# Initialisation of the attention buffers on the Pool engine, and the L1 attention pipeline that uses them

A Trainium2 kernel in raw Bass, reviewed for correctness before it was run.

## The reference

~~~python
import numpy as np
import jax
import jax.numpy as jnp
def _softmax(x, axis=-1):
    return jax.nn.softmax(x, axis=axis)
def _gelu(x):
    return jax.nn.gelu(x, approximate=True)
def _silu(x):
    return jax.nn.silu(x)
def _sigmoid(x):
    return jax.nn.sigmoid(x)
def _layernorm(x, axis=-1, eps=1e-05):
    m = jnp.mean(x, axis=axis, keepdims=True)
    v = jnp.var(x, axis=axis, keepdims=True)
    return (x - m) / jnp.sqrt(v + eps)
def _scatter_add(tgt, idx, src, axis=0):
    return tgt.at[idx].add(src)
def _segment_sum(src, seg, n):
    return jax.ops.segment_sum(src, seg, n)
kernel_name = 'mk_macaron_d2_jaxref_r8_bb349e'
def setup_inputs(seed: int=0):
    np.random.seed(seed)
    _w = jnp.asarray
    def _L0_attn_setup():
        import jax, jax.numpy as jnp
        import numpy as np
        import math
        IN_DIM = 128
        LATENT_DIM = 32
        OUT_DIM = 128
        def _kaiming(key, fan_out, fan_in):
            std = math.sqrt(2.0 / fan_in)
            return jax.random.normal(key, (fan_out, fan_in), dtype=jnp.float32) * std
        key = jax.random.key(seed)
        kx, kt, kp, kg = jax.random.split(key, 4)
        x = jax.random.normal(kx, (8, 512, IN_DIM), dtype=jnp.float32)
        W_theta = _kaiming(kt, LATENT_DIM, IN_DIM)
        W_phi = _kaiming(kp, LATENT_DIM, IN_DIM)
        W_g = _kaiming(kg, OUT_DIM, IN_DIM)
        return {'x': x, 'W_theta': W_theta, 'W_phi': W_phi, 'W_g': W_g}
    _L0_attn_in = _L0_attn_setup()
    def _L0_ffn_setup():
        import jax, jax.numpy as jnp
        import numpy as np
        D_IN, D_HID = (128, 512)
        def _ternary(key, shape):
            return jax.random.randint(key, shape, -1, 2).astype(jnp.float32)
        def _tlin(x, w, s):
            return jnp.einsum('bsi,oi->bso', x, w) * s
        key = jax.random.key(seed)
        ks = jax.random.split(key, 12)
        inv = lambda fan: 1.0 / np.sqrt(fan).astype(np.float32)
        return {'x': jax.random.normal(ks[0], (4, 256, D_IN), dtype=jnp.float32), 'w1_w': _ternary(ks[1], (D_HID, D_IN)), 'w1_s': jax.random.uniform(ks[2], (D_HID,), dtype=jnp.float32) * inv(D_IN), 'w2_w': _ternary(ks[3], (D_HID, D_IN)), 'w2_s': jax.random.uniform(ks[4], (D_HID,), dtype=jnp.float32) * inv(D_IN), 'h1_w': _ternary(ks[5], (D_HID, D_HID)), 'h1_s': jax.random.uniform(ks[6], (D_HID,), dtype=jnp.float32) * inv(D_HID), 'h2_w': _ternary(ks[7], (D_HID, D_HID)), 'h2_s': jax.random.uniform(ks[8], (D_HID,), dtype=jnp.float32) * inv(D_HID), 'w3_w': _ternary(ks[9], (D_IN, D_HID)), 'w3_s': jax.random.uniform(ks[10], (D_IN,), dtype=jnp.float32) * inv(D_HID)}
    _L0_ffn_in = _L0_ffn_setup()
    def _L1_attn_setup():
        import jax, jax.numpy as jnp
        import numpy as np
        NUM_HEADS = 16
        THETA = 10000.0
        def _rope(x, theta):
            S, d_k = (x.shape[1], x.shape[-1])
            k = jnp.arange(d_k // 2, dtype=jnp.float32)
            inv_freq = theta ** (-2.0 * k / d_k)
            ang = jnp.arange(S, dtype=jnp.float32)[:, None] * inv_freq
            cos = jnp.cos(ang)[None, :, None, :]
            sin = jnp.sin(ang)[None, :, None, :]
            x_even = x[..., 0::2]
            x_odd = x[..., 1::2]
            y_even = cos * x_even - sin * x_odd
            y_odd = sin * x_even + cos * x_odd
            y = jnp.stack([y_even, y_odd], axis=-1)
            return y.reshape(x.shape)
        key = jax.random.key(seed)
        ks = jax.random.split(key, 5)
        B, S, D = (2, 256, 128)
        std = 1.0 / np.sqrt(D)
        return {'in_features': jax.random.normal(ks[0], (B, S, D), dtype=jnp.float32), 'W_Q': jax.random.normal(ks[1], (D, D), dtype=jnp.float32) * std, 'W_K': jax.random.normal(ks[2], (D, D), dtype=jnp.float32) * std, 'W_V': jax.random.normal(ks[3], (D, D), dtype=jnp.float32) * std, 'W_O': jax.random.normal(ks[4], (D, D), dtype=jnp.float32) * std}
    _L1_attn_in = _L1_attn_setup()
    def _L1_ffn_setup():
        import jax, jax.numpy as jnp
        import numpy as np
        B, L, H = (8, 256, 128)
        E, K, R = (8, 2, 64)
        def _gates(cls_tok, Wr):
            logits = cls_tok @ Wr.T
            top_vals, top_idx = jax.lax.top_k(logits, K)
            neg_inf = jnp.full_like(logits, -jnp.inf)
            rows = jnp.arange(logits.shape[0])[:, None]
            masked = neg_inf.at[rows, top_idx].set(top_vals)
            return jax.nn.softmax(masked, axis=-1)
        key = jax.random.key(seed)
        k1, k2, k3, k4 = jax.random.split(key, 4)
        x = jax.random.normal(k1, (B, L, H), dtype=jnp.float32)
        Wr = jax.random.normal(k2, (E, H), dtype=jnp.float32) * (1.0 / np.sqrt(H))
        A = jax.random.normal(k3, (E, R, H), dtype=jnp.float32) * (1.0 / np.sqrt(H))
        Bw = jax.random.normal(k4, (E, H, R), dtype=jnp.float32) * (1.0 / np.sqrt(R))
        return {'x': x, 'Wr': Wr, 'A': A, 'Bw': Bw}
    _L1_ffn_in = _L1_ffn_setup()
    _d = {'L0_attn_x': _L0_attn_in['x'], 'L0_attn_W_theta': _L0_attn_in['W_theta'], 'L0_attn_W_phi': _L0_attn_in['W_phi'], 'L0_attn_W_g': _L0_attn_in['W_g'], 'L0_ffn_w1_w': _L0_ffn_in['w1_w'], 'L0_ffn_w1_s': _L0_ffn_in['w1_s'], 'L0_ffn_w2_w': _L0_ffn_in['w2_w'], 'L0_ffn_w2_s': _L0_ffn_in['w2_s'], 'L0_ffn_h1_w': _L0_ffn_in['h1_w'], 'L0_ffn_h1_s': _L0_ffn_in['h1_s'], 'L0_ffn_h2_w': _L0_ffn_in['h2_w'], 'L0_ffn_h2_s': _L0_ffn_in['h2_s'], 'L0_ffn_w3_w': _L0_ffn_in['w3_w'], 'L0_ffn_w3_s': _L0_ffn_in['w3_s'], 'L1_attn_W_Q': _L1_attn_in['W_Q'], 'L1_attn_W_K': _L1_attn_in['W_K'], 'L1_attn_W_V': _L1_attn_in['W_V'], 'L1_attn_W_O': _L1_attn_in['W_O'], 'L1_ffn_Wr': _L1_ffn_in['Wr'], 'L1_ffn_A': _L1_ffn_in['A'], 'L1_ffn_Bw': _L1_ffn_in['Bw']}
    _x0 = _d['L0_attn_x']
    _d['L0_attn_x'] = jax.random.normal(jax.random.fold_in(jax.random.key(seed), 1), (16, 256, 128), dtype=_x0.dtype)
    del _x0
    return _d
def reference(L0_attn_x, L0_attn_W_theta, L0_attn_W_phi, L0_attn_W_g, L0_ffn_w1_w, L0_ffn_w1_s, L0_ffn_w2_w, L0_ffn_w2_s, L0_ffn_h1_w, L0_ffn_h1_s, L0_ffn_h2_w, L0_ffn_h2_s, L0_ffn_w3_w, L0_ffn_w3_s, L1_attn_W_Q, L1_attn_W_K, L1_attn_W_V, L1_attn_W_O, L1_ffn_Wr, L1_ffn_A, L1_ffn_Bw):
    def _L0_attn_ref(x, W_theta, W_phi, W_g):
        import jax, jax.numpy as jnp
        import numpy as np
        import math
        IN_DIM = 128
        LATENT_DIM = 32
        OUT_DIM = 128
        def _kaiming(key, fan_out, fan_in):
            std = math.sqrt(2.0 / fan_in)
            return jax.random.normal(key, (fan_out, fan_in), dtype=jnp.float32) * std
        theta_x = jnp.einsum('bnf,lf->bnl', x, W_theta)
        phi_x = jnp.einsum('bnf,lf->bnl', x, W_phi)
        fun_g_x = jnp.einsum('bnf,of->bno', x, W_g)
        scale = 1.0 / math.sqrt(IN_DIM)
        att = jnp.einsum('bnl,bml->bnm', theta_x, phi_x) * scale
        return jnp.einsum('bnm,bmo->bno', att, fun_g_x)
    def _L0_ffn_ref(x, w1_w, w1_s, w2_w, w2_s, h1_w, h1_s, h2_w, h2_s, w3_w, w3_s):
        import jax, jax.numpy as jnp
        import numpy as np
        D_IN, D_HID = (128, 512)
        def _ternary(key, shape):
            return jax.random.randint(key, shape, -1, 2).astype(jnp.float32)
        def _tlin(x, w, s):
            return jnp.einsum('bsi,oi->bso', x, w) * s
        h = jax.nn.silu(_tlin(x, w1_w, w1_s)) * _tlin(x, w2_w, w2_s)
        h = jax.nn.gelu(_tlin(h, h1_w, h1_s), approximate=False)
        h = jax.nn.gelu(_tlin(h, h2_w, h2_s), approximate=False)
        return _tlin(h, w3_w, w3_s)
    def _L1_attn_ref(in_features, W_Q, W_K, W_V, W_O):
        import jax, jax.numpy as jnp
        import numpy as np
        NUM_HEADS = 16
        THETA = 10000.0
        def _rope(x, theta):
            S, d_k = (x.shape[1], x.shape[-1])
            k = jnp.arange(d_k // 2, dtype=jnp.float32)
            inv_freq = theta ** (-2.0 * k / d_k)
            ang = jnp.arange(S, dtype=jnp.float32)[:, None] * inv_freq
            cos = jnp.cos(ang)[None, :, None, :]
            sin = jnp.sin(ang)[None, :, None, :]
            x_even = x[..., 0::2]
            x_odd = x[..., 1::2]
            y_even = cos * x_even - sin * x_odd
            y_odd = sin * x_even + cos * x_odd
            y = jnp.stack([y_even, y_odd], axis=-1)
            return y.reshape(x.shape)
        B, S, D = in_features.shape
        H = NUM_HEADS
        d_k = D // H
        scale = 1.0 / np.sqrt(np.float32(d_k))
        q = jnp.einsum('kd,bsd->bsk', W_Q, in_features).reshape(B, S, H, d_k)
        k = jnp.einsum('kd,bsd->bsk', W_K, in_features).reshape(B, S, H, d_k)
        v = jnp.einsum('vd,bsd->bsv', W_V, in_features).reshape(B, S, H, d_k)
        q = _rope(q, THETA)
        k = _rope(k, THETA)
        q = q.transpose(0, 2, 1, 3)
        k = k.transpose(0, 2, 1, 3)
        v = v.transpose(0, 2, 1, 3)
        scores = jnp.einsum('bhqd,bhkd->bhqk', q, k) * scale
        causal = jnp.tril(jnp.ones((S, S), dtype=bool))
        scores = jnp.where(causal[None, None], scores, -jnp.inf)
        attn = jax.nn.softmax(scores, axis=-1)
        out = jnp.einsum('bhqk,bhkd->bhqd', attn, v)
        out = out.transpose(0, 2, 1, 3).reshape(B, S, D)
        return jnp.einsum('dv,bsv->bsd', W_O, out)
    def _L1_ffn_ref(x, Wr, A, Bw):
        import jax, jax.numpy as jnp
        import numpy as np
        B, L, H = (8, 256, 128)
        E, K, R = (8, 2, 64)
        def _gates(cls_tok, Wr):
            logits = cls_tok @ Wr.T
            top_vals, top_idx = jax.lax.top_k(logits, K)
            neg_inf = jnp.full_like(logits, -jnp.inf)
            rows = jnp.arange(logits.shape[0])[:, None]
            masked = neg_inf.at[rows, top_idx].set(top_vals)
            return jax.nn.softmax(masked, axis=-1)
        gates = _gates(x[:, 0, :], Wr)
        mid = jnp.einsum('blh,erh->belr', x, A)
        expert_out = jnp.einsum('belr,ehr->belh', mid, Bw)
        weighted = jnp.einsum('be,belh->blh', gates, expert_out)
        return x + weighted
    x = L0_attn_x
    x = x + 0.5 * _L0_ffn_ref(_layernorm(x, axis=-1), L0_ffn_w1_w, L0_ffn_w1_s, L0_ffn_w2_w, L0_ffn_w2_s, L0_ffn_h1_w, L0_ffn_h1_s, L0_ffn_h2_w, L0_ffn_h2_s, L0_ffn_w3_w, L0_ffn_w3_s)
    x = x + _L0_attn_ref(_layernorm(x, axis=-1), L0_attn_W_theta, L0_attn_W_phi, L0_attn_W_g)
    x = x + 0.5 * _L0_ffn_ref(_layernorm(x, axis=-1), L0_ffn_w1_w, L0_ffn_w1_s, L0_ffn_w2_w, L0_ffn_w2_s, L0_ffn_h1_w, L0_ffn_h1_s, L0_ffn_h2_w, L0_ffn_h2_s, L0_ffn_w3_w, L0_ffn_w3_s)
    x = x + 0.5 * _L1_ffn_ref(_layernorm(x, axis=-1), L1_ffn_Wr, L1_ffn_A, L1_ffn_Bw)
    x = x + _L1_attn_ref(_layernorm(x, axis=-1), L1_attn_W_Q, L1_attn_W_K, L1_attn_W_V, L1_attn_W_O)
    x = x + 0.5 * _L1_ffn_ref(_layernorm(x, axis=-1), L1_ffn_Wr, L1_ffn_A, L1_ffn_Bw)
    return x
_drawn_inputs = setup_inputs
def setup_inputs(seed=0):
    import zlib
    import numpy as np
    out = dict(_drawn_inputs(seed))
    spreads = {}
    factors = {}
    for name, (base, spread) in spreads.items():
        noise = np.random.default_rng([zlib.crc32(name.encode()), seed]).standard_normal(out[name].shape)
        drawn = base * np.exp(spread * noise) if base else spread * noise
        out[name] = jnp.asarray(drawn.astype(out[name].dtype))
    for name, factor in factors.items():
        out[name] = (out[name] * factor).astype(out[name].dtype)
    return out
~~~

## The kernel before

This version failed with a data race:

~~~text
RaceCondition: Serialization hazard (Pool instruction with Q7 core 6 writing SBUF partitions 96-111 then Pool instruction with Q7 core 0 writing SBUF partitions 96-111): the earlier instruction is Pool instruction #300 and engine Pool is only synchronized with Pool instructions through #291 when the current instruction issues; two Q7 cores both reading, or both writing, the same 16 SBUF partitions at the same time can corrupt data and hang the Pool engine (seen on trn2 hardware). Make the Pool engine wait for the earlier instruction's completion before it issues the current one.
Earlier instruction:
I-10170 :  PL Memset out=[dt.float32@QS0_set:[[4096, 128], [1, 4096]]] mode=Const constant=0  update:S[s_pool]++1
Current instruction:
I-10171 :  PL Memset out=[dt.float32@KS0_set+98304:[[1024, 32], [1, 1024]]] mode=Const constant=1065353216  update:S[s_pool]++1
~~~

~~~python
from contextlib import ExitStack
from types import CellType, FunctionType
import numpy as np
import concourse.bass as bass
from concourse import mybir
F32 = mybir.dt.float32
F32R = mybir.dt.float32r
BF16 = mybir.dt.bfloat16
ALU = mybir.AluOpType
ACT = mybir.ActivationFunctionType
AX = mybir.AxisListType.X
NB = 16
S = 256
D = 128
HID = 512
NC = 8
TC = 512
NH = 16
DK = 8
EPS = 1e-5
NEG = -1.0e30
LEAD = 7
def bound(fn):
    cells = tuple(CellType(c.cell_contents) for c in fn.__closure__ or ())
    return FunctionType(fn.__code__, fn.__globals__, fn.__name__, fn.__defaults__, cells)
class Tok:
    def __init__(self, sem, val):
        self.sem, self.val = sem, val
class Queue:
    def __init__(self, sem):
        self.sem, self.n, self.ops = sem, 0, []
    def put(self, fn, waits=(), lo=False, inc=True):
        tok = None
        if inc:
            self.n += 1
            tok = Tok(self.sem, self.n)
        self.ops.append((bound(fn), [w for w in waits if w is not None], inc, lo))
        return tok
    def play(self, eng, lo=True):
        seen = {}
        for fn, waits, inc, is_lo in self.ops:
            for w in waits:
                if seen.get(id(w.sem), 0) < w.val:
                    eng.wait_ge(w.sem, w.val)
                    seen[id(w.sem)] = w.val
            if is_lo and not lo:
                continue
            ins = fn(eng)
            if inc:
                ins.then_inc(self.sem, 1)
class Ring:
    def __init__(self, n):
        self.n, self.i, self.free = n, -1, [[] for _ in range(n)]
    def take(self):
        self.i += 1
        return self.i % self.n, self.free[self.i % self.n]
def staggered(tasks, lag):
    live, n, tick = [], 0, 0
    tasks = list(tasks)
    while n < len(tasks) or live:
        if n < len(tasks) and tick % lag == 0:
            live.append(tasks[n])
            n += 1
        for t in list(live):
            if next(t, "end") == "end":
                live.remove(t)
        tick += 1
def build(nc, I, out):
    with ExitStack() as ctx:
        def sb(name, shape, dt=F32):
            return ctx.enter_context(nc.sbuf_tensor(name, shape, dt))
        def sem(name):
            return ctx.enter_context(nc.semaphore(name))
        X = sb("X", [128, 32, D])
        IDN = sb("IDN", [128, 128])
        HIDN = sb("HIDN", [128, 128])
        IDB = sb("IDB", [128, 128], BF16)
        MKB = sb("MKB", [128, 512], BF16)
        SC = sb("SC", [128, 17])
        TH = sb("TH", [128, 32])
        PG = sb("PG", [128, 160])
        WR = sb("WR", [128, 8])
        AE = sb("AE", [128, 4, 128])
        BT = sb("BT", [128, 4, 128])
        WQ = sb("WQ", [128, 5, 128])
        WO = sb("WO", [128, 128])
        TRI = sb("TRI", [128, 8, 8])
        MHALF = sb("MHALF", [128, 4])
        ST = sb("ST", [128, 2, 4, 6])
        MV = sb("MV", [128, 2, 4, 2])
        VE = sb("VE", [128, 2, 4])
        RS = sb("RS", [128, 2, 4])
        XN = sb("XN", [128, 2, 4, 128])
        XT = sb("XT", [128, 2, TC])
        LG = sb("LG", [128, 2, 2, 8])
        CP = sb("CP", [128, 2, 8, 8])
        CQ = sb("CQ", [128, 2, 8, 8])
        RK = sb("RK", [128, 2, 8])
        SM = sb("SM", [128, 4, 2, 8])
        MXS = sb("MXS", [128, 8])
        GS = sb("GS", [128, 2, 2, 4])
        GA = sb("GA", [128, 8, 128])
        WB = sb("WB", [128, 2, 2, 128])
        early = ExitStack()
        def se(name, shape, dt=F32):
            return early.enter_context(nc.sbuf_tensor(name, shape, dt))
        W5 = se("W5", [128, 5632])
        WH = se("WH", [128, 5632], F32R)
        WL = se("WL", [128, 5632], F32R)
        sems = {n: sem("s_" + n) for n in ("pe", "act", "dve", "pool", "sp")}
        pe, act, dve, pool, sp = (Queue(sems[n]) for n in ("pe", "act", "dve", "pool", "sp"))
        PSA = ctx.enter_context(nc.psum_tensor("PSA", [128, 8, 512], F32))
        def bank(i):
            return PSA[:, i, :]
        def dma(q, out_ap, in_ap, s, waits=()):
            def f(e):
                e.dma_start(out_ap, in_ap).then_inc(s, 16)
            q.ops.append((bound(f), [w for w in waits if w is not None], False, False))
        s_w = [sem(f"s_w{i}") for i in range(6)]
        s_x = [sem(f"s_x{i}") for i in range(NC)]
        xin = I["x"].rearrange("b (c p) d -> p (b c) d", p=128)
        xout = out.rearrange("b (c p) d -> p (b c) d", p=128)
        dma(sp, X[:, 0:4, :], xin[:, 0:4, :], s_x[0])
        dma(sp, IDN[:, :], I["ident"], s_w[0])
        dma(sp, W5[:, 0:1024], I["w5"][:, 0:1024], s_w[1])
        dma(sp, SC[:, :], I["sc"], s_w[0])
        dma(sp, MHALF[:, :], I["mhalf"], s_w[0])
        t_x = [Tok(s_x[c], 16) for c in range(NC)]
        t_w0 = Tok(s_w[0], 48)
        t_w1 = Tok(s_w[1], 16)
        dma(sp, W5[:, 1024:3072], I["w5"][:, 1024:3072], s_w[2])
        dma(sp, X[:, 4:8, :], xin[:, 4:8, :], s_x[1])
        dma(sp, W5[:, 3072:5632], I["w5"][:, 3072:5632], s_w[3])
        t_w2, t_w3 = Tok(s_w[2], 16), Tok(s_w[3], 16)
        for c in range(2, NC):
            dma(sp, X[:, 4 * c:4 * c + 4, :], xin[:, 4 * c:4 * c + 4, :], s_x[c])
        n4 = 0
        for dst, src in ((TH[:, :], "th"), (PG[:, :], "pg"), (WR[:, :], "wr"), (AE[:, :, :], "ae"), (BT[:, :, :], "bt"),
                         (WQ[:, :, :], "wq"), (WO[:, :], "wo"), (TRI[:, :, :], "tri"), (HIDN[:, :], "hident")):
            dma(sp, dst, I[src], s_w[4])
            n4 += 16
        t_w4 = Tok(s_w[4], n4)
        t_c = pool.put(lambda e: e.memset(MKB[:, :], 0.0))
        t_c = pool.put(lambda e: e.affine_select(
            out=MKB[:, :].rearrange("p (v k) -> p v k", v=4), in_=MKB[:, :].rearrange("p (v k) -> p v k", v=4),
            compare_op=ALU.is_ge, fill=NEG, base=0, pattern=[[0, 4], [-1, 128]], channel_multiplier=1), [t_c])
        t_ib = pool.put(lambda e: e.tensor_copy(IDB[:, :], IDN[:, :]), [t_w0])
        t_wh, t_wl = {}, {}
        parts = [(0, 1024, t_w1), (1024, 3072, t_w2), (3072, 5632, t_w3)]
        def split_weights(k):
            a, b, t = parts[k]
            t_wh[k] = pool.put(lambda e: e.tensor_copy(WH[:, a:b], W5[:, a:b]), [t])
            t_wl[k] = dve.put(lambda e: e.tensor_tensor(WL[:, a:b], W5[:, a:b], WH[:, a:b], ALU.subtract), [t_wh[k]])
        for k in range(3):
            split_weights(k)
        t_X = list(t_x)
        lnr = Ring(2)
        xtr = Ring(2)
        def layer_norm(c):
            i, free = lnr.take()
            for j in range(4):
                t = dve.put(lambda e, j=j: e.bn_stats(ST[:, i, j, :], X[:, 4 * c + j, :]), [t_X[c]] + free)
            for j in range(4):
                ta = dve.put(lambda e, j=j: e.bn_aggr(MV[:, i, j, :], ST[:, i, j, :]), [t])
            tv = dve.put(lambda e: e.tensor_scalar(VE[:, i, :], MV[:, i, :, 1], EPS, None, ALU.add), [ta])
            tr = pool.put(lambda e: e.tensor_tensor(RS[:, i, :], VE[:, i, :], MHALF[:, :], ALU.pow), [tv, t_w0])
            for j in range(4):
                tn = dve.put(lambda e, j=j: e.tensor_scalar(XN[:, i, j, :], X[:, 4 * c + j, :], MV[:, i, j, 0:1],
                                                            RS[:, i, j:j + 1], ALU.subtract, ALU.mult), [tr])
            return i, tn
        def transposes(i, tn, b, free):
            for j in range(4):
                t = pe.put(lambda e, j=j: e.transpose(PSA[:, b, 128 * j:128 * j + 128], XN[:, i, j, :], IDN[:, :]),
                           [tn, t_w0] + free)
            lnr.free[i] = [t]
            return t
        pr = Ring(8)
        NT = 2
        fb = []
        for n in range(NT):
            fb.append({k: se(f"{k}{n}", [128, w * TC], F32R)
                       for k, w in (("xh", 1), ("xl", 1), ("ah", 4), ("al", 4), ("bh", 4), ("bl", 4))})
            fb[n]["y"] = se(f"y{n}", [128, TC])
        gbuf = [se(f"g{n}", [128, TC]) for n in range(2)]
        hbuf = [se(f"h{n}", [128, TC]) for n in range(3)]
        fr = Ring(NT)
        gr = Ring(2)
        hr = Ring(3)
        ffn_last = []
        def split(h, th, hi, lo, free):
            ta = pool.put(lambda e: e.tensor_copy(hi, h), [th] + free)
            tb = dve.put(lambda e: e.tensor_tensor(lo, h, hi, ALU.subtract), [ta])
            return tb
        def ffn(c):
            f, ffree = fr.take()
            B = fb[f]
            i, tn = layer_norm(c)
            yield
            b, free = pr.take()
            tt = transposes(i, tn, b, free)
            th = act.put(lambda e: e.activation(B["xh"][:, :], bank(b), ACT.Copy), [tt] + ffree)
            tl = dve.put(lambda e: e.tensor_tensor(B["xl"][:, :], bank(b), B["xh"][:, :], ALU.subtract), [th])
            pr.free[b] = [tl]
            yield
            def group(o, wcol, hi, lo, kn, waits):
                n = 2 * kn
                for k in range(kn):
                    c0, m = wcol(k), hi(k)
                    pe.put(lambda e, k=k, c0=c0: e.matmul(o, WH[:, c0:c0 + 128], m, start=(k == 0), stop=False),
                           waits, inc=False)
                    pe.put(lambda e, k=k, c0=c0: e.matmul(o, WL[:, c0:c0 + 128], m, start=False, stop=False),
                           [], lo=True, inc=False)
                for k in range(kn):
                    c0, m = wcol(k), lo(k)
                    if k < kn - 1:
                        pe.put(lambda e, k=k, c0=c0: e.matmul(o, WH[:, c0:c0 + 128], m, start=False,
                                                              stop=False), inc=False)
                    else:
                        t = pe.put(lambda e, k=k, c0=c0: e.matmul(o, WH[:, c0:c0 + 128], m, start=False,
                                                                  stop=True))
                return t
            for j in range(4):
                b1, free1 = pr.take()
                t1 = group(bank(b1), lambda k: 128 * j, lambda k: B["xh"][:, :], lambda k: B["xl"][:, :], 1,
                           [tl, t_wh[0], t_wl[0]] + free1)
                b2, free2 = pr.take()
                t2 = group(bank(b2), lambda k: 512 + 128 * j, lambda k: B["xh"][:, :], lambda k: B["xl"][:, :], 1,
                           [tl, t_wh[0]] + free2)
                g, gfree = gr.take()
                ta = act.put(lambda e, b1=b1, g=g, j=j: e.activation(gbuf[g][:, :], bank(b1), ACT.Silu,
                                                                     scale=SC[:, j:j + 1]), [t1, t_w0] + gfree)
                pr.free[b1] = [ta]
                h, hfree = hr.take()
                th = dve.put(lambda e, b2=b2, g=g, h=h, j=j: e.scalar_tensor_tensor(
                    out=hbuf[h][:, :], in0=bank(b2), scalar=SC[:, 4 + j:5 + j], in1=gbuf[g][:, :], op0=ALU.mult, op1=ALU.mult),
                    [t2, ta] + hfree)
                pr.free[b2] = [th]
                gr.free[g] = [th]
                ts = split(hbuf[h][:, :], th, B["ah"][:, TC * j:TC * j + TC], B["al"][:, TC * j:TC * j + TC], [])
                hr.free[h] = [ts]
            yield
            tin = ts
            for lay, (sh, sl, dh, dl) in enumerate((("ah", "al", "bh", "bl"), ("bh", "bl", "ah", "al"))):
                k0 = 1024 + 2048 * lay
                tl2 = []
                for j in range(4):
                    b1, free1 = pr.take()
                    t1 = group(bank(b1), lambda k: k0 + 512 * k + 128 * j,
                               lambda k: B[sh][:, TC * k:TC * k + TC], lambda k: B[sl][:, TC * k:TC * k + TC], 4,
                               [tin, t_wh[1 + lay], t_wl[1 + lay]] + free1)
                    tl2.append(t1)
                    h, hfree = hr.take()
                    ta = act.put(lambda e, b1=b1, h=h, j=j: e.activation(
                        hbuf[h][:, :], bank(b1), ACT.Gelu, scale=SC[:, 8 + 4 * lay + j:9 + 4 * lay + j]), [t1] + hfree)
                    pr.free[b1] = [ta]
                    ts = split(hbuf[h][:, :], ta, B[dh][:, TC * j:TC * j + TC], B[dl][:, TC * j:TC * j + TC],
                               [tprev] if lay else [])
                    hr.free[h] = [ts]
                tprev = tl2[-1]
                tin = ts
                yield
            b1, free1 = pr.take()
            t1 = group(bank(b1), lambda k: 5120 + 128 * k, lambda k: B["ah"][:, TC * k:TC * k + TC],
                       lambda k: B["al"][:, TC * k:TC * k + TC], 4, [tin] + free1)
            ty = act.put(lambda e: e.activation(B["y"][:, :], bank(b1), ACT.Copy, scale=SC[:, 16:17]), [t1])
            pr.free[b1] = [ty]
            yield
            b2, free2 = pr.take()
            for j in range(4):
                t2 = pe.put(lambda e, j=j: e.transpose(PSA[:, b2, 128 * j:128 * j + 128],
                                                       B["y"][:, 128 * j:128 * j + 128], IDN[:, :]), [ty] + free2)
            tx = dve.put(lambda e: e.scalar_tensor_tensor(
                out=X[:, 4 * c:4 * c + 4, :].rearrange("p a d -> p (a d)"), in0=bank(b2), scalar=0.5,
                in1=X[:, 4 * c:4 * c + 4, :].rearrange("p a d -> p (a d)"), op0=ALU.mult, op1=ALU.add), [t2])
            pr.free[b2] = [tx]
            fr.free[f] = [t1, t2, tx]
            t_X[c] = tx
        def residual(c, b, t):
            tx = dve.put(lambda e: e.tensor_tensor(
                X[:, 4 * c:4 * c + 4, :].rearrange("p a d -> p (a d)"), bank(b),
                X[:, 4 * c:4 * c + 4, :].rearrange("p a d -> p (a d)"), ALU.add), [t])
            t_X[c] = tx
            return tx
        def normed_T(c, ring):
            i, tn = layer_norm(c)
            yield
            b, free = ring.take()
            tt = transposes(i, tn, b, free)
            x, xfree = xtr.take()
            te = act.put(lambda e: e.activation(XT[:, x, :], bank(b), ACT.Copy), [tt] + xfree)
            ring.free[b] = [te]
            yield (i, x, te)
        THT = se("THT", [32, 2, TC])
        PH = se("PH", [128, 2, 4, 160])
        MM = se("MM", [32, 2, 2, 128])
        l0r = Ring(2)
        def attn0(c):
            q, qfree = l0r.take()
            g = normed_T(c, pr)
            next(g)
            yield
            i, x, te = next(g)
            yield
            b, free = pr.take()
            t = pe.put(lambda e: e.matmul(PSA[0:32, b, :], TH[:, :], XT[:, x, :], start=True, stop=True),
                       [te, t_w4] + free)
            t0 = act.put(lambda e: e.activation(THT[:, q, :], PSA[0:32, b, :], ACT.Copy), [t] + qfree)
            pr.free[b] = [t0]
            for h in range(2):
                b, free = pr.take()
                for j in range(2):
                    k = 2 * h + j
                    t = pe.put(lambda e, j=j, k=k, b=b: e.matmul(PSA[:, b, 160 * j:160 * j + 160],
                                                                 XT[:, x, 128 * k:128 * k + 128], PG[:, :],
                                                                 start=True, stop=True), [te, t_w4] + free)
                tp = act.put(lambda e, h=h, b=b: e.activation(
                    PH[:, q, 2 * h:2 * h + 2, :].rearrange("p a d -> p (a d)"), PSA[:, b, 0:320], ACT.Copy),
                    [t] + qfree)
                pr.free[b] = [tp]
            xtr.free[x] = [t]
            yield
            b, free = pr.take()
            for h in range(2):
                for j in range(2):
                    k = 2 * h + j
                    t = pe.put(lambda e, j=j, k=k, h=h: e.matmul(PSA[0:32, b, 128 * h:128 * h + 128],
                                                                 PH[:, q, k, 0:32], PH[:, q, k, 32:160],
                                                                 start=(j == 0), stop=(j == 1)), [tp] + free)
            tm = act.put(lambda e: e.activation(MM[:, q, :, :].rearrange("p a d -> p (a d)"), PSA[0:32, b, 0:256],
                                                ACT.Copy, scale=float(1.0 / np.sqrt(128.0))), [t] + qfree)
            pr.free[b] = [tm]
            yield
            b, free = pr.take()
            for k in range(4):
                t = pe.put(lambda e, k=k: e.matmul(PSA[:, b, 128 * k:128 * k + 128],
                                                   THT[:, q, 128 * k:128 * k + 128], MM[:, q, k // 2, :],
                                                   start=True, stop=True), [tm, t0] + free)
            l0r.free[q] = [t]
            pr.free[b] = [residual(c, b, t)]
        moer = Ring(2)
        small = [None]
        gafree = [[]]
        def moe(c, ring):
            q, qfree = moer.take()
            g = normed_T(c, ring)
            next(g)
            yield
            i, x, te = next(g)
            yield
            b, free = ring.take()
            for h in range(2):
                t = pe.put(lambda e, h=h: e.matmul(PSA[:, b, 8 * h:8 * h + 8],
                                                   XT[:, x, 256 * h:256 * h + 1].to_broadcast([128, 128]),
                                                   WR[:, :], start=True, stop=True), [te, t_w4] + free)
            L = LG[:, q, :, :]
            tl = dve.put(lambda e: e.tensor_copy(L.rearrange("p a d -> p (a d)"), PSA[:, b, 0:16]), [t, small[0]] + qfree)
            ring.free[b] = [tl]
            for h in range(2):
                Lj = LG[:, q, h:h + 1, :].to_broadcast([128, 8, 8])
                Li = LG[:, q, h, :].rearrange("p (i o) -> p i o", o=1).to_broadcast([128, 8, 8])
                ta = dve.put(lambda e, h=h, Lj=Lj, Li=Li: e.tensor_tensor(CP[:, h, :, :], Lj, Li, ALU.is_gt), [tl])
                tb = dve.put(lambda e, h=h, Lj=Lj, Li=Li: e.tensor_tensor(CQ[:, h, :, :], Lj, Li, ALU.is_equal), [tl])
                tm_ = dve.put(lambda e, h=h: e.reduce_max(MXS[:, h:h + 1], LG[:, q, h, :], AX), [tl])
                tb = dve.put(lambda e, h=h: e.tensor_tensor(CQ[:, h, :, :], CQ[:, h, :, :], TRI[:, :, :], ALU.mult),
                             [tb])
                ta = dve.put(lambda e, h=h: e.tensor_tensor(CP[:, h, :, :], CP[:, h, :, :], CQ[:, h, :, :], ALU.add),
                             [tb, ta])
                tr_ = dve.put(lambda e, h=h: e.tensor_reduce(RK[:, h, :], CP[:, h, :, :], AX, ALU.add), [ta])
                ts = dve.put(lambda e, h=h: e.tensor_scalar(SM[:, 0, h, :], LG[:, q, h, :], MXS[:, h:h + 1], None,
                                                            ALU.subtract), [tm_])
            te_ = act.put(lambda e: e.activation(SM[:, 1, :, :], SM[:, 0, :, :], ACT.Exp), [ts])
            tk = dve.put(lambda e: e.tensor_scalar(SM[:, 2, :, :], RK[:, :, :], 2.0, None, ALU.is_lt), [tr_])
            tk = dve.put(lambda e: e.tensor_tensor(SM[:, 3, :, :], SM[:, 1, :, :], SM[:, 2, :, :], ALU.mult), [tk, te_])
            tz = dve.put(lambda e: e.tensor_reduce(MXS[:, 2:4], SM[:, 3, :, :], AX, ALU.add), [tk])
            tz = dve.put(lambda e: e.reciprocal(MXS[:, 4:6], MXS[:, 2:4]), [tz])
            for h in range(2):
                for p in range(2):
                    tg = dve.put(lambda e, h=h, p=p: e.tensor_scalar(
                        GS[64 * p:64 * p + 64, q, h, :],
                        SM[64 * p:64 * p + 64, 3, h, :].rearrange("p (c t) -> p c t", t=2)[:, :, p],
                        MXS[64 * p:64 * p + 64, 4 + h:5 + h], None, ALU.mult), [tz])
            small[0] = tg
            yield
            for h in range(2):
                for k in range(4):
                    tga = pool.put(lambda e, h=h, k=k: e.tensor_scalar(GA[:, 4 * h + k, :], AE[:, k, :],
                                                                      GS[:, q, h, k:k + 1], 1.0, ALU.mult, ALU.mult),
                                   [tg] + gafree[0])
            b, free = ring.take()
            for h in range(2):
                for k in range(4):
                    t = pe.put(lambda e, h=h, k=k: e.matmul(PSA[:, b, 128 * h:128 * h + 128], GA[:, 4 * h + k, :],
                                                            BT[:, k, :], start=(k == 0), stop=(k == 3)),
                               [tga] + free)
            gafree[0] = [t]
            for h in range(2):
                tw = dve.put(lambda e, h=h: e.scalar_tensor_tensor(
                    out=WB[:, q, h, :], in0=PSA[:, b, 128 * h:128 * h + 128], scalar=0.5, in1=HIDN[:, :],
                    op0=ALU.mult, op1=ALU.add), [t])
            ring.free[b] = [tw]
            yield
            b, free = ring.take()
            for k in range(4):
                t = pe.put(lambda e, k=k: e.matmul(PSA[:, b, 128 * k:128 * k + 128],
                                                   XT[:, x, 128 * k:128 * k + 128], WB[:, q, k // 2, :],
                                                   start=True, stop=True), [tw] + free)
            xtr.free[x] = [t]
            moer.free[q] = [t]
            ring.free[b] = [residual(c, b, t)]
        tasks = ([ffn(c) for c in range(NC)] + [attn0(c) for c in range(NC)] + [ffn(c) for c in range(NC)]
                 + [moe(c, pr) for c in range(NC)])
        staggered(tasks, 2)
        early.close()
        dead = [t for fl in fr.free + l0r.free for t in fl] + [t_wl[2]]
        QS = [sb(f"QS{n}", [128, NH, S], F32R) for n in range(4)]
        KS = [sb(f"KS{n}", [128, 4, S], F32R) for n in range(4)]
        PB = [sb(f"PB{n}", [128, 1536]) for n in range(2)]
        RA = [sb(f"RA{n}", [128, TC]) for n in range(2)]
        CB = [sb(f"CB{n}", [128, TC], F32R) for n in range(4)]
        OT = [sb(f"OT{n}", [128, 4, TC]) for n in range(2)]
        COS = sb("COS", [128, TC])
        SIN = sb("SIN", [128, TC])
        VC = sb("VC", [128, TC])
        LC = sb("LC", [128, TC])
        RC = sb("RC", [128, TC])
        ON = sb("ON", [128, TC])
        VA = [sb(f"VA{n}", [128, 2, NH, 32]) for n in range(4)]
        MX = sb("MX", [128, 2, 2, NH])
        MT = sb("MT", [NH, 2, 2, S], F32R)
        DQ = nc.dram_tensor("dq", [NC, 4, 128, TC], F32)
        DV = nc.dram_tensor("dv", [NC, 128, TC], F32)
        DL = nc.dram_tensor("dl", [NC, NH, TC], F32)
        s_dq = [sem(f"s_dq{c}") for c in range(NC)]
        s_qs = [sem(f"s_qs{u}") for u in range(NB)]
        s_m = [sem(f"s_m{u}") for u in range(NB)]
        s_dv = [sem(f"s_dv{c}") for c in range(NC)]
        s_vl = [sem(f"s_vl{c}") for c in range(NC)]
        s_cs = sem("s_cs")
        for dst, src in ((COS, "cos"), (SIN, "sin")):
            dma(sp, dst[:, :], I[src], s_cs, dead)
        t_cs = Tok(s_cs, 32)
        SCALE = float(1.0 / np.sqrt(np.float32(DK)))
        last_moe = [t for fl in pr.free for t in fl]
        t_z = []
        for n in range(4):
            t_z.append([pool.put(lambda e, n=n: e.memset(QS[n][:, :, :].bitcast(F32), 0.0), dead),
                        pool.put(lambda e, n=n: e.memset(KS[n][96:128, :, :].bitcast(F32), 1.0), dead),
                        pool.put(lambda e, n=n: e.memset(VA[n][:, :, :, 8:32], 1.0), dead)])
        msr = Ring(2)
        MB = [6, 7]
        msr.free = [list(last_moe), list(last_moe)]
        class Misc:
            def take(self):
                k, f = msr.take()
                return MB[k], f
            class free_(list):
                pass
        class BankFree:
            def __setitem__(self, b, toks):
                msr.free[b - 6] = toks
        misc = Misc()
        misc.free = BankFree()
        t_dq, t_qs, t_m, t_v = {}, {}, {}, {}
        cb_free = [[], []]
        ra_free = [[]]
        qfree = [[z for z in zz] + dead for zz in t_z]
        vfree = [[zz[2]] for zz in t_z]
        def prep(c):
            g = normed_T(c, misc)
            next(g)
            yield
            i, x, te = next(g)
            yield
            for side in range(2):
                ba, fa = misc.take()
                t1 = pe.put(lambda e: e.matmul(bank(ba), WQ[:, 2 * side, :], XT[:, x, :], start=True, stop=True),
                            [te, t_w4] + fa)
                bb, fb_ = misc.take()
                t2 = pe.put(lambda e: e.matmul(bank(bb), WQ[:, 2 * side + 1, :], XT[:, x, :], start=True, stop=True),
                            [te, t_w4] + fb_)
                ta = dve.put(lambda e: e.tensor_tensor(RA[0][:, :], bank(ba), COS[:, :], ALU.mult),
                             [t1, t_cs] + ra_free[0] + dead)
                misc.free[ba] = [ta]
                tb = dve.put(lambda e: e.tensor_tensor(RA[1][:, :], bank(bb), SIN[:, :], ALU.mult), [t2])
                misc.free[bb] = [tb]
                ts = pool.put(lambda e: e.tensor_tensor(RA[0][:, :], RA[0][:, :], RA[1][:, :], ALU.add), [ta, tb])
                th = pool.put(lambda e: e.tensor_copy(CB[2 * side][:, :], RA[0][:, :]), [ts] + cb_free[side])
                tl = dve.put(lambda e: e.tensor_tensor(CB[2 * side + 1][:, :], RA[0][:, :], CB[2 * side][:, :],
                                                       ALU.subtract), [th])
                ra_free[0] = [tl]
                for n in (2 * side, 2 * side + 1):
                    dma(sp, DQ[c, n], CB[n][:, :].bitcast(F32), s_dq[c], [th, tl])
                cb_free[side] = [Tok(s_dq[c], 64)]
                yield
            t_dq[c] = Tok(s_dq[c], 64)
            yield
            b, free = misc.take()
            for k in range(4):
                t = pe.put(lambda e, k=k: e.matmul(PSA[:, b, 128 * k:128 * k + 128], XT[:, x, 128 * k:128 * k + 128],
                                                   WQ[:, 4, :], start=True, stop=True), [te] + free)
            xtr.free[x] = [t]
            for h in range(2):
                u = 2 * c + h
                tv = act.put(lambda e, h=h, u=u: e.activation(
                    VA[u % 4][:, :, :, 0:8],
                    PSA[:, b, 256 * h:256 * h + 256].rearrange("p (k h d) -> p k h d", k=2, h=NH), ACT.Copy),
                    [t] + vfree[u % 4] + dead)
                t_v[u] = tv
            misc.free[b] = [tv]
        def reloc(u):
            c, h = divmod(u, 2)
            w = [t_dq[c]] + qfree[u % 4]
            K, Q = KS[u % 4], QS[u % 4]
            cols = slice(S * h, S * h + S)
            for t, n in enumerate((2, 2, 3)):
                dma(sp, K[32 * t:32 * t + 32, :, :].bitcast(F32),
                    DQ[c, n].rearrange("(g r) t -> r g t", g=4)[:, :, cols], s_qs[u], w)
            for t, n in enumerate((0, 1, 0)):
                for v in range(4):
                    dma(sp, Q[32 * t + 8 * v:32 * t + 8 * v + 8, :, :].bitcast(F32)
                        .rearrange("p (g v) t -> p g v t", v=4)[:, :, v, :],
                        DQ[c, n].rearrange("(g v d) t -> v d g t", g=4, v=4)[v][:, :, cols], s_qs[u], w)
            t_qs[u] = Tok(s_qs[u], 15 * 16)
        t_r = [None, None]
        t_mx = {}
        mxfree = [[], []]
        def pass1(u, g):
            K, Q = KS[u % 4], QS[u % 4]
            w = [t_qs[u], t_ib] + (last_moe if u == 0 and g == 0 else [])
            for v in range(4):
                pe.put(lambda e, v=v: e.matmul(PSA[:, 2, 128 * v:128 * v + 128], Q[0:96, 4 * g + v, 0:128],
                                               K[0:96, g, 0:128], start=(v == 0), stop=False, skip_group_check=True),
                       w + [t_r[0]], inc=False)
            ta = pe.put(lambda e: e.matmul(PSA[:, 2, :], IDB[:, :], MKB[:, :], start=False, stop=True,
                                           skip_group_check=True))
            for p in range(2):
                for v in range(2):
                    pe.put(lambda e, v=v, p=p: e.matmul(PSA[:, p, 256 * v:256 * v + 256],
                                                        Q[0:96, 4 * g + 2 * p + v, 128:256], K[0:96, g, :],
                                                        start=(v == 0), stop=False, skip_group_check=True),
                           w + [t_r[1]], inc=False)
                tb = pe.put(lambda e, p=p: e.matmul(
                    PSA[:, p, :].rearrange("p (v k) -> p v k", v=2)[:, :, 128:256], IDB[:, :],
                    MKB[:, 0:256].rearrange("p (v k) -> p v k", v=2), start=False, stop=True, skip_group_check=True))
            t_r[0] = dve.put(lambda e: e.tensor_reduce(
                MX[:, u % 2, 0, 4 * g:4 * g + 4], PSA[:, 2, :].rearrange("p (v k) -> p v k", v=4), AX, ALU.max),
                [ta] + mxfree[u % 2])
            t_r[1] = dve.put(lambda e: e.tensor_reduce(
                MX[:, u % 2, 1, 4 * g:4 * g + 4],
                PSA[:, 0:2, :].rearrange("p b (v k) -> p (b v) k", v=2), AX, ALU.max), [tb])
            if g == 3:
                b, free = misc.take()
                for k in range(2):
                    t = pe.put(lambda e, k=k: e.transpose(PSA[0:NH, b, 128 * k:128 * k + 128], MX[:, u % 2, k, :],
                                                          IDN[:, :]), [t_r[0], t_r[1]] + free)
                mxfree[u % 2] = [t]
                th = dve.put(lambda e: e.tensor_scalar(MT[:, u % 2, 0, :], PSA[0:NH, b, 0:256], -1.0, None, ALU.mult),
                             [t, Tok(s_m[u - 2], 32) if u >= 2 else None])
                tl = dve.put(lambda e: e.scalar_tensor_tensor(
                    out=MT[:, u % 2, 1, :], in0=PSA[0:NH, b, 0:256], scalar=-1.0, in1=MT[:, u % 2, 0, :],
                    op0=ALU.mult, op1=ALU.subtract), [th])
                misc.free[b] = [tl]
                for k in range(2):
                    dma(sp, Q[96 + k:97 + k, :, :].bitcast(F32), MT[:, u % 2, k, :].bitcast(F32), s_m[u], [th, tl])
                t_m[u] = Tok(s_m[u], 32)
        t_e = [None]
        t_pb = {}
        pbfree = [[], []]
        nslot = [0]
        otfree = [[], []]
        t_ot = {}
        def pass2(u, g):
            K, Q = KS[u % 4], QS[u % 4]
            w = [t_m[u], t_e[0]] + (last_moe if u == 0 and g == 0 else [])
            for v in range(4):
                pe.put(lambda e, v=v: e.matmul(PSA[:, 3 + v // 2, 256 * (v % 2):256 * (v % 2) + 256], K[:, g, 0:128],
                                               Q[:, 4 * g + v, :], start=(v % 2 == 0), stop=True,
                                               skip_group_check=True), w, inc=False)
            for v in range(4):
                t = pe.put(lambda e, v=v: e.matmul(PSA[:, 5, 128 * v:128 * v + 128], K[:, g, 128:256],
                                                   Q[:, 4 * g + v, 128:256], start=(v == 0), stop=True,
                                                   skip_group_check=True), w)
            if g == 3:
                qfree[u % 4] = [t]
            p = (4 * u + g) % 2
            te = act.put(lambda e: e.activation(PB[p][:, :], PSA[:, 3:6, :].rearrange("p a b -> p (a b)"), ACT.Exp,
                                                scale=SCALE), [t] + pbfree[p] + dead)
            t_e[0] = te
            pool.put(lambda e: e.affine_select(
                out=PB[p][:, 0:1024].rearrange("p (v q) -> p v q", v=4)[:, :, 0:128],
                in_=PB[p][:, 0:1024].rearrange("p (v q) -> p v q", v=4)[:, :, 0:128],
                compare_op=ALU.is_ge, fill=0.0, base=0, pattern=[[0, 4], [1, 128]], channel_multiplier=-1), [te])
            t_pb[4 * u + g] = pool.put(lambda e: e.affine_select(
                out=PB[p][:, 1024:1536].rearrange("p (v q) -> p v q", v=4),
                in_=PB[p][:, 1024:1536].rearrange("p (v q) -> p v q", v=4),
                compare_op=ALU.is_ge, fill=0.0, base=0, pattern=[[0, 4], [1, 128]], channel_multiplier=-1), [te])
        def weigh(u, g):
            p = (4 * u + g) % 2
            c, h = divmod(u, 2)
            b, free = misc.take()
            V = VA[u % 4]
            for v in range(4):
                pe.put(lambda e, v=v: e.matmul(PSA[32 * v:32 * v + 32, b, 0:256], V[:, 0, 4 * g + v, :],
                                               PB[p][:, 256 * v:256 * v + 256], start=True, stop=False),
                       [t_pb[4 * u + g], t_v[u], t_v[2 * c + 1]] + free, inc=False)
            for v in range(4):
                t = pe.put(lambda e, v=v: e.matmul(PSA[32 * v:32 * v + 32, b, 128:256], V[:, 1, 4 * g + v, :],
                                                   PB[p][:, 1024 + 128 * v:1152 + 128 * v], start=False, stop=True))
            pbfree[p] = [t]
            if g == 3:
                vfree[u % 4] = [t]
            to = act.put(lambda e: e.activation(OT[c % 2][:, g, S * h:S * h + S], PSA[:, b, 0:256], ACT.Copy),
                         [t] + otfree[c % 2] + dead)
            misc.free[b] = [to]
            t_ot[c] = to
        vcfree = [[]]
        def fin(c):
            O = OT[c % 2]
            for v in range(4):
                dma(sp, DV[c].rearrange("(g v d) t -> v d g t", g=4, v=4)[v], O[32 * v:32 * v + 8, :, :], s_dv[c],
                    [t_ot[c]])
                dma(sp, DL[c].rearrange("(g v) t -> v g t", v=4)[v:v + 1], O[32 * v + 8:32 * v + 9, :, :], s_dv[c],
                    [t_ot[c]])
            td = Tok(s_dv[c], 128)
            otfree[c % 2] = [td]
            yield
            dma(sp, VC[:, :], DV[c], s_vl[c], [td] + vcfree[0] + dead)
            dma(sp, LC[:, :], DL[c].rearrange("h (o t) -> h o t", o=1).to_broadcast([NH, 8, TC]), s_vl[c],
                [td] + vcfree[0] + dead)
            yield
            yield
            tr = dve.put(lambda e: e.reciprocal(RC[:, :], LC[:, :]), [Tok(s_vl[c], 32)] + dead)
            to = dve.put(lambda e: e.tensor_tensor(ON[:, :], VC[:, :], RC[:, :], ALU.mult), [tr] + vcfree[0])
            vcfree[0] = [to]
            yield
            b, free = misc.take()
            for k in range(4):
                t = pe.put(lambda e, k=k: e.matmul(PSA[:, b, 128 * k:128 * k + 128], ON[:, 128 * k:128 * k + 128],
                                                   WO[:, :], start=True, stop=True), [to] + free)
            vcfree[0] = [t]
            misc.free[b] = [residual(c, b, t)]
        jobs = []
        def step():
            for j in list(jobs):
                if next(j, "end") == "end":
                    jobs.remove(j)
        for s in range(-16, 4 * NB + LEAD + 2):
            if s % 8 == 0 and s // 8 + 1 < NC or s == -16 or s == -12:
                pass
            for c in range(NC):
                if s == 8 * c - 12:
                    jobs.append(prep(c))
            step()
            if (s + 5) % 4 == 0 and 0 <= (s + 5) // 4 < NB:
                reloc((s + 5) // 4)
            if 0 <= s < 4 * NB:
                pass1(s // 4, s % 4)
            k = s - LEAD
            if 0 <= k < 4 * NB:
                pass2(k // 4, k % 4)
            k -= 1
            if 0 <= k < 4 * NB:
                weigh(k // 4, k % 4)
                if k % 8 == 7:
                    jobs.append(fin(k // 8))
        while jobs:
            step()
        pr.free = [[t_r[0], t_r[1]]] * 3 + [[t_e[0]]] * 3 + list(msr.free)
        pr.i = -1
        s_out = sem("s_out")
        def last(c):
            g = moe(c, pr)
            for _ in g:
                yield
            dma(sp, xout[:, 4 * c:4 * c + 4, :], X[:, 4 * c:4 * c + 4, :], s_out, [t_X[c]])
        staggered([last(c) for c in range(NC)], 2)
        def end(e):
            e.wait_ge(s_out, 16 * NC)
        sp.ops.append((end, [], False, False))
        block = ctx.enter_context(nc.Block())
        @block.sync
        def _(e):
            sp.play(e)
        @block.tensor
        def _(e):
            pe.play(e)
        @block.vector
        def _(e):
            dve.play(e)
        @block.scalar
        def _(e):
            act.play(e)
        @block.gpsimd
        def _(e):
            pool.play(e)
def kernel(**inputs):
    import concourse.bacc as bacc
    from concourse.bass_utils import run_bass_kernel_spmd
    w = {k: np.ascontiguousarray(v) for k, v in inputs.items()}
    T = lambda a: np.ascontiguousarray(a.T)
    def rows(a):
        return np.ascontiguousarray(a.reshape(-1, 128, a.shape[1]).transpose(1, 0, 2).reshape(128, -1))
    sw = np.arange(128) ^ 1
    arrays = {"x": w["L0_attn_x"]}
    arrays["w5"] = np.concatenate([T(w["L0_ffn_w1_w"]), T(w["L0_ffn_w2_w"]), rows(T(w["L0_ffn_h1_w"])),
                                   rows(T(w["L0_ffn_h2_w"])), rows(T(w["L0_ffn_w3_w"]))], axis=1)
    arrays["sc"] = np.concatenate([w[f"L0_ffn_{n}_s"].reshape(-1, 128).T for n in ("w1", "w2", "h1", "h2", "w3")],
                                  axis=1)
    arrays["th"] = T(w["L0_attn_W_theta"])
    arrays["pg"] = np.concatenate([T(w["L0_attn_W_phi"]), T(w["L0_attn_W_g"])], axis=1)
    arrays["wr"] = T(w["L1_ffn_Wr"])
    arrays["ae"] = rows(w["L1_ffn_A"].reshape(512, 128)).reshape(128, 4, 128)
    arrays["bt"] = rows(w["L1_ffn_Bw"].transpose(0, 2, 1).reshape(512, 128)).reshape(128, 4, 128)
    q, k = w["L1_attn_W_Q"], w["L1_attn_W_K"]
    arrays["wq"] = np.stack([q.T, q[sw].T, k.T, k[sw].T, w["L1_attn_W_V"].T], axis=1)
    arrays["wo"] = T(w["L1_attn_W_O"])
    f32 = np.float32
    arrays["ident"] = np.eye(128, dtype=f32)
    arrays["hident"] = np.eye(128, dtype=f32) * f32(0.5)
    arrays["mhalf"] = np.full((128, 4), -0.5, f32)
    i, j = np.arange(8)[:, None], np.arange(8)[None, :]
    arrays["tri"] = np.ascontiguousarray(np.broadcast_to((j < i).astype(f32), (128, 8, 8)))
    inv = (f32(10000.0) ** (f32(-2.0) * np.arange(4, dtype=f32) / f32(8))).astype(f32)
    ang = np.arange(S, dtype=f32)[:, None] * inv
    d = np.arange(128) % 8
    arrays["cos"] = np.tile(np.cos(ang).astype(f32)[:, d // 2].T, (1, 2))
    arrays["sin"] = np.tile((np.sin(ang).astype(f32)[:, d // 2] * np.where(d % 2, f32(1), f32(-1))).T, (1, 2))
    arrays = {k: np.ascontiguousarray(v) for k, v in arrays.items()}
    nc = bacc.Bacc("TRN2", target_bir_lowering=False, num_devices=1)
    I = {k: nc.dram_tensor(f"in_{k}", v.shape, mybir.dt.from_np(v.dtype), kind="ExternalInput").ap()
         for k, v in arrays.items()}
    out = nc.dram_tensor("out_0", (NB, S, D), F32, kind="ExternalOutput").ap()
    build(nc, I, out)
    r = run_bass_kernel_spmd(nc, [{f"in_{k}": v for k, v in arrays.items()}], core_ids=[0])
    return r.results[0]["out_0"]
~~~

## The change

The change puts the twelve memsets that prepare `QS`, `KS` and `VA` into one explicit chain on the Pool engine. Each waits for the completion of the one before, because the `KS` memset covers only partitions 96-127 and is served by other Q7 cores than a 128-partition memset. The last token of each trip is appended to `dead`, so the next trip and all later users of the reused space wait for it. The rest of the attention schedule (prep, relocation, two score passes, weighting, finish) is unchanged.

~~~diff
--- before.py
+++ after.py
@@ -442,11 +442,13 @@
         SCALE = float(1.0 / np.sqrt(np.float32(DK)))
         last_moe = [t for fl in pr.free for t in fl]
         t_z = []
         for n in range(4):
-            t_z.append([pool.put(lambda e, n=n: e.memset(QS[n][:, :, :].bitcast(F32), 0.0), dead),
-                        pool.put(lambda e, n=n: e.memset(KS[n][96:128, :, :].bitcast(F32), 1.0), dead),
-                        pool.put(lambda e, n=n: e.memset(VA[n][:, :, :, 8:32], 1.0), dead)])
+            za = pool.put(lambda e: e.memset(QS[n][:, :, :].bitcast(F32), 0.0), dead)
+            zb = pool.put(lambda e: e.memset(KS[n][96:128, :, :].bitcast(F32), 1.0), dead + [za])
+            zc = pool.put(lambda e: e.memset(VA[n][:, :, :, 8:32], 1.0), dead + [zb])
+            t_z.append([za, zb, zc])
+            dead = dead + [zc]
         msr = Ring(2)
         MB = [6, 7]
         msr.free = [list(last_moe), list(last_moe)]
         class Misc:
~~~

## The check

The check is the build for the chip, then a run in the instruction-level simulator with its race detector on. The run must end, and the outputs must be finite and agree with the reference within bounds. The ways it can end:

A. it passes
B. a data race: two accesses to the same memory (SBUF, PSUM or DRAM) that nothing orders, a PSUM bank conflict among them
C. a semaphore race: a wait that different increments can meet, or an increment or clear that is not ordered with a wait and can change what the wait sees
D. deadlock or hang: instructions wait on each other for ever, whether the build finds the cycle, the simulator stops, or the run times out
E. NaN or inf turns up in an output or on the way
F. wrong values: finite, but they differ from the reference by more than the check allows
G. a read of memory that was never written or still holds another tile's data, or an access out of bounds
H. the build refuses the kernel: no space, an operand or instruction that the hardware rules do not allow, or a check of the builder such as low-precision accumulation
I. the chip stops the program with an error

## The review, before the run

**The memset chain.** `zb` waits on `za`, `zc` on `zb`, and the next `za` waits on `zc` through `dead = dead + [zc]`. `play` emits a real `wait_ge` on Pool's own semaphore, since nothing marks it as seen. The Trainium skill's "GPSIMD Engine Reference" says that consecutive Pool instructions are no barrier between Q7 cores. `KS[n][96:128]` is the only partial-partition Pool operand, so the reported hazard is closed. `bound` copies the cells at `put`, so dropping `n=n` is harmless.

**Reused space.** `dead` holds the last PE and DVE tokens of both FFN slots and the last PE tokens of `attn0`. Earlier Pool and ACT accesses are covered transitively. The rebinding only adds Pool tokens to later users. Safe.

**Deadlock.** Every wait names a token created earlier in program order, and each queue plays in that order. Safe.

**Semaphore counts.** All match and all wait for the full count:
- `s_dq`: 4 DMAs, 64.
- `s_qs`: 3 + 12 DMAs, 240.
- `s_m` and `s_vl`: 2 DMAs, 32.
- `s_dv`: 8 DMAs, 128.

**QS/KS reuse.** `reloc(u)` is created at s = 4u-5. `pass2(u-4, 3)`, which sets `qfree`, is created at s = 4(u-4)+3+7 = 4u-6. The token is fresh by one step. Safe.

**PB, OT, MT, CB, RA.**
- `weigh(k-2)` is created at s = k+6, before `pass2(k)` at k+7.
- `fin(c)` sets `otfree` at s = 8c+16, before s = 8c+24.
- `MT` waits on `s_m[u-2]`.
- `CB` and `RA` are ordered through `cb_free`, `th` and `tl`. All safe.

**PSUM.** Banks 0-2 are held by `t_r`, 3-5 by `t_e`, 6-7 by `msr`; each take and release falls in one segment. Start flags clear per bank and quadrant, and later writes overwrite or add as intended. Safe.

**VA reuse, the least trusted place.** `prep(c)` starts at s = 8c-12 and has five yields before its V segment, so the writes to `VA[u % 4][:, :, :, 0:8]` are created at s = 8c-7. They wait on `[t] + vfree[u % 4] + dead`, and that list is read at that moment. `vfree[u % 4] = [t]` is set only in `weigh(u, 3)`, created at s = 4u+3+8.

For c = 2, u = 4 and 5 take slots 0 and 1 at s = 9. The old tenants u = 0 and 1 are weighed at s = 8..11 and s = 12..15. At s = 9 `vfree[0]` still holds only the memset token, so it does not protect `VA[0]`.

The orders around s = 9 are:
- ACT: `te(0,1)`, `to(0,0)`, `tv(4)`, `tv(5)`, `te(0,2)`.
- PE: V matmuls of `prep(2)`, `pass1(2,1)`, `pass2(0,2)`, `weigh(0,1)`.

`weigh(0,1)` reads `VA[0][:, 0, 4+v, :]` and `VA[0][:, 1, 4+v, :]`. It waits on `t_pb[1]`, `t_v[0]`, `t_v[1]` and its bank's token. No other misc take falls between the V segment and `weigh(0,1)`, so it gets the other bank, last released by `to(0,0)`. `pass2(0,2)` waits only for `te(0,1)`. Nothing puts `weigh(0,1)` after `tv(4)`.

In the other direction, `tv(4)` waits for the V matmuls, which PE issues before `weigh(0,1)`. The ACT write and the PE read of `VA[0]` are therefore unordered.

From `weigh(0,2)` on, the read is ordered after the overwrite. Without a detector, unit 0 would use unit 4's values and the output would be wrong. The earlier run stopped at the memsets, so it says nothing about this stretch.

**Numerics and unwritten reads.** `QS` is fully zeroed. `KS` is covered by DMA plus ones, and `VA` by memset plus ACT. The mask is -1e30 times 0 or 1, with no NaN. Exponents of entries masked afterwards stay small at this scale.

**Build.** The same tensors and operands already built.

A 2%, B 88%, C 1%, D 1%, E 1%, F 4%, G 1%, H 1%, I 1%

Forecast: B

## The result

The version failed with a data race.

~~~text
RaceCondition: Single-core race (core 0)
READ(VA0) without proper synchronization with prior op WRITE(VA0) which is Activation instruction #291, but this READ is only synchronized with Activation instructions through #290.
Prior Instruction I-9304 : ACT Activation wait:S[s_pe]>=759 out=[dt.float32@VA0_set:[[1024, 128], [32, 32], [1, 8]]] in=[dt.float32@PSA_set+3072:[[4096, 128], [1, 256]], 0, 1, 0] func=ActivationFunctionType.Copy  update:S[s_act]++1
Current Instruction I-3677 :  PE Matmult wait:S[s_act]>=290 out=[dt.float32@PSA_set+3584:[[4096, 32], [1, 256]]] in=[dt.float32@PB1_set:[[1536, 128], [1, 256]], dt.float32@VA0_set+128:[[1024, 128], [1, 32]]] start_tensor_calc=True stop_tensor_calc=False tile_size=(128, 32) tile_position=(0, 0) 
~~~

## The repair

A later version passed the same check. Against the failing version:

~~~diff
--- before.py
+++ after.py
@@ -462,7 +462,7 @@
                 msr.free[b - 6] = toks
         misc = Misc()
         misc.free = BankFree()
-        t_dq, t_qs, t_m, t_v = {}, {}, {}, {}
+        t_dq, t_qs, t_m, t_v, t_xt = {}, {}, {}, {}, {}
         cb_free = [[], []]
         ra_free = [[]]
         qfree = [[z for z in zz] + dead for zz in t_z]
@@ -495,7 +495,9 @@
                 cb_free[side] = [Tok(s_dq[c], 64)]
                 yield
             t_dq[c] = Tok(s_dq[c], 64)
-            yield
+            t_xt[c] = (x, te)
+        def values(c):
+            x, te = t_xt[c]
             b, free = misc.take()
             for k in range(4):
                 t = pe.put(lambda e, k=k: e.matmul(PSA[:, b, 128 * k:128 * k + 128], XT[:, x, 128 * k:128 * k + 128],
@@ -647,14 +649,14 @@
                 if next(j, "end") == "end":
                     jobs.remove(j)
         for s in range(-16, 4 * NB + LEAD + 2):
-            if s % 8 == 0 and s // 8 + 1 < NC or s == -16 or s == -12:
-                pass
             for c in range(NC):
                 if s == 8 * c - 12:
                     jobs.append(prep(c))
             step()
             if (s + 5) % 4 == 0 and 0 <= (s + 5) // 4 < NB:
                 reloc((s + 5) // 4)
+            if s % 8 == 0 and 0 <= s // 8 < NC:
+                values(s // 8)
             if 0 <= s < 4 * NB:
                 pass1(s // 4, s % 4)
             k = s - LEAD
~~~

## Which parts matter

Each of these was run through the same check:

- only the part of the repair at lines 465 to 465 (from `t_dq, t_qs, t_m, t_v = {}, {}, {}, {}`) of the failing version: failed with a data race, as before
- only the part of the repair at lines 650 to 651 (from `if s % 8 == 0 and s // 8 + 1 < NC or s == -16 or s == -12:`) of the failing version: failed with a data race, as before
- the repair without its part at lines 650 to 651 (from `if s % 8 == 0 and s // 8 + 1 < NC or s == -16 or s == -12:`) of the failing version: passed the check

## Why

**The fault.** `prep(c)` writes the values of units 2c and 2c+1 into two of the four rotating `VA` slots before the old tenants of those slots have been fully weighed. It also looks up the reuse token before that token exists. The write waits on `[t] + vfree[u % 4] + dead`, and the list is read when the instruction is queued. The protecting token is stored only by `vfree[u % 4] = [t]` in `weigh(u, 3)`.

**The schedule.** `prep(c)` starts at s = 8c-12 and reaches its V segment after five yields, at s = 8c-7. `weigh` for the old tenant 2c-4 is queued at s = 8c-8 to 8c-5, and for tenant 2c-3 at s = 8c-4 to 8c-1. From c = 2 on, the first tenant has had one of its four weighings queued and the second none. For c = 2 the lookup happens at s = 9, when `vfree[0]` still holds only the memset token `zz[2]`.

**Matching the message.**
- Every `act.put` increments `s_act`. Sixteen `ffn` tasks of 14, eight `attn0` of 5 and eight `moe` of 2 make 280.
- In the attention phase #281-#283 belong to `prep(0)`, #284-#286 to `prep(1)` and #287 is the XT copy of `prep(2)`.
- #288 and #289 are the Exps of `pass2(0,0)` and `pass2(0,1)`. #290 is the `OT` copy of `weigh(0,0)`. #291 is the V copy for u = 4.
- Counting `misc.take()` calls puts that copy's input in bank 6 (`PSA_set+3072`) and the output of `weigh(0,1)` in bank 7 (`PSA_set+3584`).
- The read uses `PB1` and `VA0_set+128`, that is g = 1, v = 0. Its strongest Activation wait is bank 7's release, `wait:S[s_act]>=290`, one short of #291.

On its side the ACT write waits for nothing later on PE than the V matmuls, which precede `weigh(0,1)` in the PE queue. Neither access waits for the other.

**More than an unordered pair.** `weigh(0,2)` waits for `t_pb[2]`, which waits for an Exp queued on ACT after #291. It therefore reads `VA0` after unit 4 has overwritten it.

**The repair.** The V segment becomes `values(c)`, called at s = 8c. The old tenants' last weighings are queued at 8c-5 and 8c-1, so both `vfree` entries now hold their PE tokens. The first new reader, `weigh(2c, 0)`, is queued at 8c+8. `XT` stays safe: slot x is released at 8c and taken again by `prep(c+2)` at 8c+5. This is a cure. The write now waits for the real last read, and that version also passed the value check.

**Which lines count.**
- Lines 650 to 651 are a branch whose body is `pass`. Removing them alone still raced, and the repair without that removal passed, so they are irrelevant.
- Line 465 alone still raced. Its change only adds the `t_xt` dictionary that hands `(x, te)` to `values`.
- The split of `prep` and the call `values(s // 8)` carry the cure. Neither was run apart from the other.

The memset chain did not cause this race. The lines that write values into `VA`, read them and keep `vfree` are the same in the version before, whose run stopped at the Pool memsets.

**Not settled.** No run shows which values the failing version would have produced with the detector off.

## On a chip

Yes, it would do harm: later weighings of a unit would use another unit's values, giving finite, wrong outputs, and nothing in the kernel would report it. This rests on the code, where `weigh(0,2)` comes after the overwrite. It also rests on the Trainium skill's "Trainium Architecture — The Big Picture", which says that engines run their own streams and synchronise only through semaphores; no chip run is shown.

## The review in hindsight

The review named the buffer, the two instructions and the letter. The deciding step was to treat `vfree[u % 4]` as a list read at queue time. It placed both ends on the s axis: the write at s = 8c-7, and `vfree[u % 4] = [t]` only at s = 4u+3+8. "At s = 9 `vfree[0]` still holds only the memset token" is the fault.

It then closed the other routes by which the pair might have been ordered. It followed the bank ring far enough to see that `weigh(0,1)` gets the other bank, "last released by `to(0,0)`". That is the `s_act>=290` in the message. It also noted that the write waits for the V matmuls, which PE issues before the read.

It rightly did not take the earlier run, which stopped at the memsets, as evidence for the later code. The same lateness test, applied to `QS` and `KS`, cleared them by one step.

## What to carry to other kernels

When a software pipeline keeps reuse tokens in a Python list, put the step that stores the token and the step that reads the list on one time axis, for every rotating buffer. A list read before the last reader is queued gives a wait that looks present and does not cover that reader. After a fix for an early race, check the code that the stopped run never reached, since its silence says nothing about those lines.
